# A change to a kernel

A Trainium2 kernel in raw Bass. Each change is traced through the code before it is run; then its result is given, and at the end why.

## The inputs

The reference program's inputs, by name, type and shape:

~~~text
x: float32 [4, 256, 512]
ctx_4096: float32 [4, 64, 512]
g_xattn: float32 [2]
g_ffn: float32 [2]
L0_xattn_Wq: float32 [512, 4096]
L0_xattn_bq: float32 [4096]
L0_xattn_Wkv: float32 [512, 2048]
L0_xattn_bkv: float32 [2048]
L0_xattn_Wo: float32 [4096, 512]
L0_xattn_bo: float32 [512]
L0_ffn_w_gate_up: float32 [2752, 512]
L0_ffn_w_down: float32 [512, 1376]
L1_xattn_Wq: float32 [512, 4096]
L1_xattn_Wk: float32 [512, 1024]
L1_xattn_Wv: float32 [512, 1024]
L1_xattn_Wo: float32 [4096, 512]
L1_xattn_q_norm_w: float32 [128]
L1_xattn_k_norm_w: float32 [128]
L1_ffn_base_W: float32 [512, 512]
L1_ffn_gate_W: float32 [28, 512]
L1_ffn_lora_A: float32 [28, 8, 512]
L1_ffn_lora_B: float32 [28, 512, 8]
~~~

## The kernel

This version passes the check below. Parts that the changes do not touch are left out, as marked.

~~~python
import concourse.bass as bass
from concourse import mybir
from contextlib import ExitStack
F32 = mybir.dt.float32
F32R = mybir.dt.float32r
ALU = mybir.AluOpType
ACT = mybir.ActivationFunctionType
AX = mybir.AxisListType
PART = 128
BATCH, SEQ, HID = 4, 256, 512
CTX = 64
CH = HID // PART
NT = BATCH * SEQ // PART
HD = 128
NKV = 8
GH = 4
# ... lines 17 to 19 left out
NEXP, RANK = 28, 8
LR = NEXP * RANK
LN_EPS, RMS_EPS = 1e-5, 1e-6
SCALE = float(HD) ** -0.5
LORA_SCALE = 16.0 / RANK
KVW = CH * 2 * HD
QW = GH * HID
def f(ap):
    return ap.bitcast(F32)
def mm3(pe, out, w, m, start, stop):
    pe.matmul(out, w[1], m[0], start=start, stop=False)
    pe.matmul(out, w[0], m[1], start=False, stop=False)
    return pe.matmul(out, w[0], m[0], start=False, stop=stop)
# ... lines 33 to 38 left out
        block.tensor(tensor)
def by_head(ap):
    return ap.rearrange("p (h n) -> p h n", h=GH)
class Kernel:
    pass
class LayerNorm:
    def __init__(self, k, sem):
        self.k = k
        self.stats, self.mv, self.ms, self.rstd, self.xn, self.turned, self.hi_done, self.split = (
            sem("ln_" + n) for n in ("stats", "mv", "ms", "rstd", "xn", "turned", "hi", "split"))
    def dve_stats(self, dve, c, t):
        k, m = self.k, NT * c + t
        dve.bn_stats(k.ln_st[:, t, :], k.x[:, t, :]).then_inc(self.stats, 1)
        dve.wait_ge(self.stats, m + 1)
        dve.bn_aggr(k.ln_mv[:, t, :], k.ln_st[:, t, :]).then_inc(self.mv, 1)
# ... lines 54 to 60 stand in the diff
        pool.wait_ge(self.ms, 2 * m + 2)
        pool.tensor_tensor(k.ln_nb[:, t:t + 1], k.ln_nb[:, t:t + 1], k.ln_rs[:, t:t + 1], ALU.mult).then_inc(self.rstd, 1)
    def act_norm(self, act, c, t):
        k, m = self.k, NT * c + t
# ... lines 65 to 71 stand in the diff
        pe.wait_ge(self.xn, m + 1)
        if m >= 2:
            pe.wait_ge(self.split, m - 1)
        for i in range(CH):
            last = pe.transpose(bank[:, i * PART:(i + 1) * PART], k.xn_tok[:, t % 2, i * PART:(i + 1) * PART], k.ident[:, :])
        last.then_inc(self.turned, 1)
    def act_hi(self, act, c, t, bank):
        k, m = self.k, NT * c + t
        act.wait_ge(self.turned, m + 1)
        act.activation(k.xnT[0][:, :, t * PART:(t + 1) * PART], bank.rearrange("p (c q) -> p c q", c=CH),
                       ACT.Copy).then_inc(self.hi_done, 1)
    def dve_lo(self, dve, c, t, bank):
        k, m = self.k, NT * c + t
        dve.wait_ge(self.hi_done, m + 1)
        dve.tensor_tensor(k.xnT[1][:, :, t * PART:(t + 1) * PART], bank.rearrange("p (c q) -> p c q", c=CH),
# ... lines 87 to 113 stand in the diff
    width = {"kv": KVW, "q": QW, "o": QW}
    arrived, hi_of, lo_of = {"kv": kv_in, "q": q_in, "o": o_in}, {"kv": kv_hi, "q": q_hi, "o": o_hi}, {"kv": kv_lo, "q": q_lo, "o": o_lo}
    def place(base, fill):
        if base is None:
            at = slot = HEAD_ORDER.index(fill)
        else:
            at, slot = base + ORDER.index(fill), HEAD + ORDER.index(fill)
        return at, k.bank[slot % 3]
    def steps_fills(s, nxt):
        return OWN_PREP.get(s, []) + (NEXT_PREP.get(s, []) if nxt else [])
    def wk_view(w, c, hp):
# ... lines 125 to 138 stand in the diff
        sp.dma_start(k.xn_tok[:, :, :].rearrange("p a b -> p (a b)"), k.d["ctxT"]).then_inc(in_ctx, 16)
        weights("kv")
        sp.dma_start(k.gate_raw[:, :], k.d["gates"].to_broadcast([PART, 4])).then_inc(in_small, 16)
        sp.dma_start(k.bo[:, :], k.d["bo"].to_broadcast([PART, HID])).then_inc(in_small, 16)
        sp.dma_start(k.normw[:, :], k.d["normw"]).then_inc(in_small, 16)
        weights("q")
        for i in range(4):
            sp.dma_start(k.x[:, 2 * i:2 * i + 2, :],
                         k.d["x"][i * 256:(i + 1) * 256, :].rearrange("(t p) c -> p t c", p=PART)).then_inc(in_x[i], 16)
        weights("o")
        with sp.Fori(1, NKV) as g:
            for kind in ("kv", "q", "o"):
                sp.wait_ge(lo_of[kind], g * CONV[kind])
                sp.dma_start(raw[kind][:, :], k.d["w0" + kind][bass.ts(g, PART), :]).then_inc(arrived[kind], 16)
        sp.wait_ge(kv_lo, NKV * CONV["kv"])
        k.ffn0_gate_up(sp, 0)
        sp.wait_ge(q_lo, NKV * CONV["q"])
        k.ffn0_down(sp, 0)
# ... lines 157 to 184 stand in the diff
                    ln.pool_rstd(pool, 1, t - 3)
                if isinstance(g, int) and g == 0:
                    pool.tensor_tensor(k.x[:, t, :], k.x[:, t, :], k.gbo[:, :], ALU.add).then_inc(bo_added, 1)
        pool.memset(k.ident[:, :], 0.0).then_inc(ident0, 1)
        pool.memset(k.minus_half[:, :], -0.5)
# ... lines 190 to 200 stand in the diff
            lo_piece("o", 0, i)
        pool.wait_ge(gbo_done, 1)
        pool.wait_ge(ln.xn, NT)
        body(0, True)
        with pool.Fori(1, NKV - 1) as g:
# ... lines 206 to 235 stand in the diff
            else:
                _, h, pr = fill
                r = slice(64 * (h % 2), 64 * (h % 2) + 64)
                for bp in range(2):
                    last = dve.tensor_tensor(k.VW[1][r, h // 2, 2 * pr + bp, :], bank[64 * bp:64 * bp + 64, :],
                                             f(k.VW[0][r, h // 2, 2 * pr + bp, :]), ALU.subtract)
            last.then_inc(prep_free, 1)
        def row_sums(g, t):
            dve.wait_ge(p_exp, NT * g + t + 1)
            dve.reciprocal(k.rinv0[:, t % 4, :], k.sum0[:, t % 2, :]).then_inc(p_rec, 1)
        def x_add(g, t):
            dve.wait_ge(o_full, NT * g + t + 1)
            if isinstance(g, int) and g == 0:
                dve.wait_ge(bo_added, t + 1)
            dve.scalar_tensor_tensor(out=k.x[:, t, :], in0=o_bank[t % 2], scalar=k.gate[:, 0:1],
                                     in1=k.x[:, t, :], op0=ALU.mult, op1=ALU.add).then_inc(x_done, 1)
        def body(g, nxt):
            base = HEAD + FILLS * g
            for s in range(NT + 3):
                n = NT * g + s
                if s >= 4:
                    x_add(g, s - 4)
                    if not nxt and s - 4 <= LN_TILES:
                        dve.wait_ge(x_done, n - 3)
# ... lines 260 to 280 stand in the diff
                    ln.dve_lo(dve, 1, s - 7, ln_bank(s - 7))
            x_add(g, NT - 1)
        def stats(t):
            dve.wait_ge(in_x[t // 2], 16)
# ... lines 285 to 315 stand in the diff
        body(NKV - 1, False)
        ln.dve_lo(dve, 1, LN_TILES, ln_bank(LN_TILES))
    def scalar(act):
        def prep(base, fill):
# ... lines 320 to 331 stand in the diff
            else:
                _, h, pr = fill
                r = slice(64 * (h % 2), 64 * (h % 2) + 64)
# ... lines 335 to 345 stand in the diff
                    act.activation(k.pT0[0][:, s % 2, :], pt_bank[:, 0:256], ACT.Copy).then_inc(pt_hi, 1)
                if s < NT:
# ... lines 348 to 356 stand in the diff
                    ln.act_hi(act, 1, s - 6, ln_bank(s - 6))
        act.wait_ge(in_small, 48)
# ... lines 359 to 369 stand in the diff
            ln.act_hi(act, 0, t, head_bank(t))
# ... lines 371 to 378 stand in the diff
        body(NKV - 1, False)
    def tensor(pe):
        def prep(base, fill, g):
            (at, bank), kind = place(base, fill), fill[0]
# ... lines 383 to 401 stand in the diff
                               [w[:, 2 * hp + h, c * PART:(c + 1) * PART] for w in wq4],
# ... lines 403 to 408 stand in the diff
                           [w[:, h, :] for w in wo4], True, True)
            last.then_inc(prep_full, 1)
        def body(g, first, nxt):
            base = HEAD + FILLS * g
            for s in range(NT + 3):
                n = NT * g + s
                for fill in OWN_PREP.get(s, []):
                    prep(base, fill, g)
                for fill in NEXT_PREP.get(s, []) if nxt else []:
                    prep(base, fill, g + 1)
                if s < NT:
                    if s == 0:
                        pe.wait_ge(prep_free, base)
                    if not (first and s < 2):
# ... lines 423 to 431 stand in the diff
                    if not (first and t == 0):
                        pe.wait_ge(pt_lo, n - 2)
                    for hp in range(2):
                        last = pe.transpose(pt_bank[:, hp * PART:(hp + 1) * PART],
                                            k.p0[:, t % 4, hp * PART:(hp + 1) * PART], k.ident[:, :])
                    last.then_inc(pt_full, 1)
                if s >= 3:
# ... lines 439 to 445 stand in the diff
                        pe.wait_ge(x_done, n - 4)
                    for hp in range(2):
                        last = mm3(pe, o_bank[t % 2], [w[:, t % 2, hp * PART:(hp + 1) * PART] for w in k.pT0],
                                   [w[:, hp, t // 2, :] for w in k.VW], hp == 0, hp == 1)
                    last.then_inc(o_full, 1)
                if not nxt and s == 6:
                    pe.wait_ge(prep_free, base + OWN)
# ... lines 453 to 466 stand in the diff
            body(g, False, True)
        body(NKV - 1, False, False)
    run(nc, sync, gpsimd, vector, scalar, tensor)
def ffn0_buffers(k, scope, sb, pair):
    k.raw_gu1 = sb(scope, "raw_gu1", [CH * 2 * PART])
    k.w_gu = [k.w_kv, pair(scope, "w_gu1", [CH * 2 * PART])]
    k.w_dn = pair(scope, "w_dn", [IC, HID])
    k.hT = pair(scope, "hT", [IC, 512])
    k.f_tanh, k.f_a, k.f_h = (sb(scope, n, [2, 512]) for n in ("f_tanh", "f_a", "f_h"))
def ffn0_loads(k, sem):
    k.gu_in = [sem(f"f0_gu_in{n}") for n in range(2)]
    k.gu_wlo, k.dn_in, k.dn_lo = sem("f0_gu_wlo"), [sem(f"f0_dn_in{n}") for n in range(3)], sem("f0_dn_lo")
    k.DN = [(k.raw_q, 0, 4), (k.raw_o, 4, 8), (k.raw_q, 8, 11)]
    def gate_up(sp, n):
# ... lines 481 to 484 left out
        sp.dma_start((k.raw_gu1 if n % 2 else k.raw_kv)[:, 0:w], k.d["w_gu"][:, i * 1024:i * 1024 + w]).then_inc(k.gu_in[n % 2], 16)
    def slices(i0, i1):
        full = min(i1, IC - 1) - i0
        return [(slice(0, PART), i0, full)] + ([(slice(0, ILAST), IC - 1, 1)] if i1 == IC else [])
    def down(sp, j):
        raw, i0, i1 = k.DN[j]
        if j == 2:
            sp.wait_ge(k.dn_lo, 4)
        for rows, i, n in slices(i0, i1):
            src = k.d["w_down"][i * PART:i * PART + rows.stop * n, :].rearrange("(n p) c -> p n c", n=n)
            dst = raw[rows, (i - i0) * HID:(i - i0 + n) * HID].rearrange("p (n c) -> p n c", n=n)
# ... lines 496 to 500 left out
    def w_hi(dve, n):
        raw, hi, _ = chunk(n)
        dve.wait_ge(k.gu_in[n % 2], 16 * (n // 2 + 1))
        dve.tensor_copy(hi, raw).then_inc(k.gu_whi, 1)
    def w_lo(eng, n):
        raw, hi, lo = chunk(n)
        eng.wait_ge(k.gu_whi, n + 1)
        eng.tensor_tensor(lo, raw, f(hi), ALU.subtract).then_inc(k.gu_wlo, 1)
    k.gu_whi = sem("f0_gu_whi")
    k.ffn0_gate_up, k.ffn0_down, k.ffn0_slices, k.ffn0_w_hi, k.ffn0_w_lo = gate_up, down, slices, w_hi, w_lo
def ffn0_phase(nc, k, sem, ln):
    gu_in, gu_wlo, dn_in, dn_lo, DN, dn_slices = k.gu_in, k.gu_wlo, k.dn_in, k.dn_lo, k.DN, k.ffn0_slices
    dn_hi = sem("f0_dn_hi")
    gu_full, tanh_done, a_done, h_done = sem("f0_gu_full"), sem("f0_tanh"), sem("f0_a"), sem("f0_h")
    h_hi, h_lo, o_full, x_done = sem("f0_h_hi"), sem("f0_h_lo"), sem("f0_o_full"), sem("f0_x_done")
# ... lines 516 to 520 left out
    def width(i):
# ... lines 522 to 528 left out
    with nc.Block() as block:
# ... lines 530 to 542 left out
        def _(pool):
            def dn(i):
                j, p = i // 4, slice(0, width(i))
                raw, i0, _ = DN[j]
                pool.wait_ge(dn_hi, j + 1)
                pool.tensor_tensor(k.w_dn[1][p, i, :], raw[p, (i - i0) * HID:(i - i0 + 1) * HID],
                                   f(k.w_dn[0][p, i, :]), ALU.subtract).then_inc(dn_lo, 1)
            for n, (half, i) in enumerate(STEPS):
# ... lines 551 to 558 left out
                pool.tensor_tensor(k.hT[1][p, i, :], k.f_h[p, n % 2, :], f(k.hT[0][p, i, :]), ALU.subtract).then_inc(h_lo, 1)
# ... lines 560 to 564 left out
        def _(dve):
            def dn(j):
                raw, i0, i1 = DN[j]
# ... lines 568 to 574 left out
            for n, (half, i) in enumerate(STEPS):
# ... lines 576 to 582 left out
                dve.scalar_tensor_tensor(out=k.f_a[p, s, :], in0=k.f_tanh[p, s, :], scalar=1.0, in1=gate_bank[s][p, :],
                                         op0=ALU.add, op1=ALU.mult).then_inc(a_done, 1)
# ... lines 585 to 587 left out
                dve.scalar_tensor_tensor(out=k.f_h[p, s, :], in0=k.f_a[p, s, :], scalar=0.5, in1=up_bank[s][p, :],
                                         op0=ALU.mult, op1=ALU.mult).then_inc(h_done, 1)
# ... lines 590 to 593 left out
                if i == IC - 1:
                    for j in range(4):
                        dve.wait_ge(o_full, 4 * half + j + 1)
                        t = 4 * half + j
                        dve.scalar_tensor_tensor(out=k.x[:, t, :], in0=o_bank[j][:, :], scalar=k.gate[:, 2:3],
                                                 in1=k.x[:, t, :], op0=ALU.mult, op1=ALU.add).then_inc(x_done, 1)
                        dve.wait_ge(x_done, t + 1)
# ... lines 601 to 607 left out
        def _(act):
            def hi(n):
# ... lines 610 to 612 left out
                act.activation(k.hT[0][p, i, :], k.f_h[p, n % 2, :], ACT.Copy).then_inc(h_hi, 1)
            for n, (half, i) in enumerate(STEPS):
                p = slice(0, width(i))
                act.wait_ge(gu_full, n + 1)
                act.activation(k.f_tanh[p, n % 2, :], gate_bank[n % 2][p, :], ACT.Tanh, scale=0.5).then_inc(tanh_done, 1)
# ... lines 618 to 627 left out
        def _(pe):
            for n, (half, i) in enumerate(STEPS):
# ... lines 630 to 641 left out
                if i == IC - 1:
                    if half == 0:
                        pe.wait_ge(dn_lo, IC)
                    for j in range(4):
# ... lines 646 to 653 left out
                        last.then_inc(o_full, 1)
# ... lines 655 to 657 left out
def attn1_loads(k, sem):
    k.a1_in = {kind: sem("a1_in_" + kind) for kind in ("kv", "q", "o")}
    raw = {"kv": k.raw_kv[:, 0:KVW], "q": k.raw_q[:, :], "o": k.raw_o[:, :]}
    def load(sp, kind):
        sp.dma_start(raw[kind], k.d["w1" + kind][0:PART, :]).then_inc(k.a1_in[kind], 16)
    def split_kv(dve):
        dve.wait_ge(k.a1_in["kv"], 16)
        dve.tensor_copy(k.w_kv[0][:, :], raw["kv"]).then_inc(k.a1_kv_whi, 1)
        dve.wait_ge(k.a1_kv_whi, 1)
        dve.tensor_tensor(k.w_kv[1][:, :], raw["kv"], f(k.w_kv[0][:, :]), ALU.subtract).then_inc(k.a1_kv_wlo, 2)
    k.a1_kv_whi, k.a1_kv_wlo = sem("a1_kv_whi"), sem("a1_kv_wlo")
    k.attn1_load, k.attn1_split_kv = load, split_kv
def attn1_buffers(k, scope, sb, pair):
    k.w_q, k.w_o = pair(scope, "w1q", [CH, GH * HD]), pair(scope, "w1o", [GH, HID])
# ... lines 672 to 680 left out
    k.ssq, k.rq, k.mx, k.nb, k.rs, k.rinv = (sb(scope, n, [2 * GH]) for n in ("ssq", "rq", "mx", "nb", "rs", "rinv"))
def attn1_phase(nc, k, sem, ln):
# ... lines 683 to 686 left out
    kv_full, kv_hi, kv_split, cx_full, cx_hi, cx_split = sems("kv_full", "kv_hi", "kv_split", "cx_full", "cx_hi", "cx_split")
# ... lines 688 to 693 left out
    s_full, mx_ready, nb_ready, exp_done, rinv_ready, p_scaled, stats_set, p_scaled_pool = sems(
        "s_full", "mx", "nb", "exp", "rinv", "p_scaled", "stats_set", "p_scaled_pool")
    CONV = {"kv": 2, "q": 4, "o": 4}
# ... lines 697 to 700 left out
    ctx4 = [w[:, :].rearrange("p (c n) -> p c n", c=CH) for w in k.ctxT]
# ... lines 702 to 706 left out
    raw = {"kv": k.raw_kv, "q": k.raw_q, "o": k.raw_o}
    arrived = k.a1_in
# ... lines 709 to 711 left out
    def y_bank(b, kind, j=0):
# ... lines 713 to 715 left out
    def x_bank(b, kind, j=0):
# ... lines 717 to 739 left out
    with nc.Block() as block:
# ... lines 741 to 794 left out
        def _(dve):
# ... lines 796 to 942 left out
            def own_lo(kind):
                dve.wait_ge(whi[kind], 1)
                dve.tensor_tensor(flat[kind][1][:, :], raw[kind][:, 0:cols[kind]], f(flat[kind][0][:, :]),
                                  ALU.subtract).then_inc(wlo[kind], CONV[kind])
# ... lines 947 to 951 left out
        def _(act):
# ... lines 953 to 966 left out
            def body(g, first, nxt):
                for b in range(BATCH):
# ... lines 969 to 1008 left out
                    for j, (tile, hp) in enumerate(PAIRS):
                        act.wait_ge(nb_ready, 4 * n + j + 1)
                        for h in (2 * hp, 2 * hp + 1):
                            i = tile * GH + h
                            last = act.activation(k.p1[:, tile, h, :], s_pair(j)[:, h % 2, :], ACT.Exp,
                                                  bias=k.nb[:, i:i + 1], scale=k.rq[:, i:i + 1],
# ... lines 1015 to 1031 left out
        def _(pe):
# ... lines 1033 to 1089 left out
            def body(g, first, nxt):
                for b in range(BATCH):
# ... lines 1092 to 1100 left out
                            last = mm3(pe, y_bank(b, "kv")[:, tile * 256:tile * 256 + 256],
                                       [w[:, c, t * PART:(t + 1) * PART] for w in k.xnT],
                                       [w[:, c, :] for w in w_kv3], c == 0, c == CH - 1)
# ... lines 1104 to 1156 left out
                    if prev:
                        if b == 1:
                            pe.wait_ge(o_wlo, CONV["o"] * (g + 1))
# ... lines 1160 to 1176 left out
def ffn1_loads(k, sem):
    k.f1_in = {kind: sem("f1_in_" + kind) for kind in ("kv", "q", "o")}
    def load(sp, kind):
        done = k.f1_in[kind]
        if kind == "kv":
            sp.dma_start(k.raw_kv[:, 0:CH * (LR + NEXP)], k.d["w_ag"]).then_inc(done, 16)
        elif kind == "q":
            sp.dma_start(k.raw_q[:, :], k.d["w_base"]).then_inc(done, 16)
        else:
            sp.dma_start(k.raw_o[:, 0:HID], k.d["w_b"][0:PART, :]).then_inc(done, 16)
            sp.dma_start(k.raw_o[0:LR - PART, HID:2 * HID], k.d["w_b"][PART:LR, :]).then_inc(done, 16)
    def split_ag(dve):
        raw = k.raw_kv[:, 0:CH * (LR + NEXP)].rearrange("p (c n) -> p c n", c=CH)
        hi, lo = [w[:, :].rearrange("p (c n) -> p c n", c=CH)[:, :, 0:LR + NEXP] for w in k.w_kv]
        dve.wait_ge(k.f1_in["kv"], 16)
        dve.tensor_copy(hi, raw).then_inc(k.ag_hi, 1)
        dve.wait_ge(k.ag_hi, 1)
        dve.tensor_tensor(lo, raw, f(hi), ALU.subtract).then_inc(k.ag_lo, 1)
    k.ag_hi, k.ag_lo, k.ag_pad = sem("f1_ag_hi"), sem("f1_ag_lo"), sem("f1_ag_pad")
# ... lines 1196 to 1202 left out
    k.gap, k.eg, k.pr = sb(scope, "gap", [2, 1]), sb(scope, "eg", [2, 1]), sb(scope, "pr", [2, 4])
# ... lines 1204 to 1206 left out
def ffn1_phase(nc, k, sem, ln):
    def sems(*names):
        return [sem("f1_" + n) for n in names]
    w_in, b_in = k.f1_in["q"], k.f1_in["o"]
    w_hi, w_lo, b_hi, b_lo = sems("w_hi", "w_lo", "b_hi", "b_lo")
    ag_full, ag_out, o_full, t_full, t_hi, t_lo, x_done, stored = sems(
# ... lines 1213 to 1217 left out
    with nc.Block() as block:
        @block.sync
        def _(sp):
            for t in range(NT):
                sp.wait_ge(x_done, t + 1)
# ... lines 1223 to 1226 left out
        def _(pool):
            pool.iota(k.iota_i[:, :], pattern=[[1, NEXP]], base=0, channel_multiplier=0).then_inc(iota_i, 1)
            pool.wait_ge(b_hi, 1)
            pool.tensor_tensor(k.w_b[1][:, 0, :], k.raw_o[:, 0:HID], f(k.w_b[0][:, 0, :]), ALU.subtract)
            pool.tensor_tensor(k.w_b[1][0:R1, 1, :], k.raw_o[0:R1, HID:2 * HID], f(k.w_b[0][0:R1, 1, :]),
                               ALU.subtract).then_inc(b_lo, 1)
# ... lines 1233 to 1235 left out
        def _(dve):
# ... lines 1237 to 1244 left out
            dve.tensor_tensor(k.w_base[1][:, :, :], raw_base, f(k.w_base[0][:, :, :]), ALU.subtract).then_inc(w_lo, 1)
            dve.wait_ge(b_in, 32)
            dve.tensor_copy(k.w_b[0][:, 0, :], k.raw_o[:, 0:HID])
            dve.tensor_copy(k.w_b[0][0:R1, 1, :], k.raw_o[0:R1, HID:2 * HID]).then_inc(b_hi, 1)
# ... lines 1249 to 1252 left out
            for s in range(NT + 2):
# ... lines 1254 to 1256 left out
                if s < NT:
# ... lines 1258 to 1276 left out
                    dve.tensor_tensor(k.hg[:, u, :].rearrange("p (e r) -> p e r", r=RANK),
                                      k.ag[:, u, 0:LR].rearrange("p (e r) -> p e r", r=RANK),
                                      k.gm[:, u, :].unsqueeze(2).to_broadcast([PART, NEXP, RANK]),
                                      ALU.mult).then_inc(hg_done, 1)
                if 1 <= s <= NT:
# ... lines 1282 to 1284 left out
                    dve.tensor_tensor(k.hgT[1][0:R1, u, 1, :], t_bank[u][0:R1, PART:2 * PART],
                                      f(k.hgT[0][0:R1, u, 1, :]), ALU.subtract).then_inc(t_lo, 1)
                if s >= 2:
                    t = s - 2
                    dve.wait_ge(o_full, t + 1)
                    dve.scalar_tensor_tensor(out=k.x[:, t, :], in0=o_bank[t % 3][:, :], scalar=k.gate[:, 3:4],
                                             in1=k.x[:, t, :], op0=ALU.mult, op1=ALU.add).then_inc(x_done, 1)
        @block.scalar
        def _(act):
            for s in range(NT + 1):
# ... lines 1295 to 1300 left out
                if s < NT:
# ... lines 1302 to 1304 left out
                    act.activation(k.ag[:, s % 2, :], ag_bank[s % 2][:, 0:256], ACT.Copy).then_inc(ag_out, 1)
                    act.wait_ge(t_gap, s + 1)
                    act.activation(k.eg[:, s % 2, :], k.gap[:, s % 2, :], ACT.Exp).then_inc(exp_done, 1)
                if s >= 1:
# ... lines 1309 to 1311 left out
                    act.activation(k.hgT[0][0:R1, u, 1, :], t_bank[u][0:R1, PART:2 * PART], ACT.Copy).then_inc(t_hi, 1)
        @block.tensor
        def _(pe):
            pe.wait_ge(k.ag_pad, 1)
            for s in range(NT + 2):
# ... lines 1317 to 1319 left out
                if s < NT:
# ... lines 1321 to 1331 left out
                    if s >= 3:
                        pe.wait_ge(x_done, s - 2)
# ... lines 1334 to 1336 left out
                if 1 <= s <= NT:
# ... lines 1338 to 1343 left out
                    pe.transpose(t_bank[u][:, 0:PART], k.hg[:, u, 0:PART], k.ident[:, :])
                    pe.transpose(t_bank[u][0:R1, PART:2 * PART], k.hg[:, u, PART:LR], k.ident[:, :]).then_inc(t_full, 1)
                if s >= 2:
# ... lines 1347 to 1349 left out
                    pe.wait_ge(t_lo, t + 1)
                    mm3(pe, o_bank[t % 3][:, :], [w[:, t % 2, 0, :] for w in k.hgT], [w[:, 0, :] for w in k.w_b], False, False)
                    mm3(pe, o_bank[t % 3][:, :], [w[0:R1, t % 2, 1, :] for w in k.hgT],
                        [w[0:R1, 1, :] for w in k.w_b], False, True).then_inc(o_full, 1)
def build(nc, d, out, phases=("attn0", "ffn0", "attn1", "ffn1")):
    k = Kernel()
    k.d = d
    with ExitStack() as stack:
        def sem(name):
            return stack.enter_context(nc.semaphore(name))
        def sb(scope, name, shape, dtype=F32):
            return scope.enter_context(nc.sbuf_tensor(name, [PART] + shape, dtype))
        def pair(scope, name, shape):
            return [sb(scope, name + part, shape, F32R) for part in ("_hi", "_lo")]
# ... lines 1364 to 1371 stand in the diff
        k.raw_q, k.raw_o = sb(stack, "raw_q", [GH * HID]), sb(stack, "raw_o", [GH * HID])
        k.raw_kv = sb(stack, "raw_kv", [CH * 2 * HD + GH + 2])
        k.psum = stack.enter_context(nc.psum_tensor("psum", [PART, 8 * 512], F32))
        k.bank = [k.psum[:, n * 512:(n + 1) * 512] for n in range(8)]
        k.out = out
        k.ln_st, k.ln_mv, k.ln_rs = sb(stack, "ln_st", [NT, 6]), sb(stack, "ln_mv", [NT, 2]), sb(stack, "ln_rs", [NT])
        k.ln_nb = sb(stack, "ln_nb", [NT])
        k.w_kv = pair(stack, "w_kv", [KVW])
        k.xn_tok = sb(stack, "xn_tok", [2, HID])
        ln = LayerNorm(k, sem)
        ffn0_loads(k, sem)
        attn1_loads(k, sem)
        ffn1_loads(k, sem)
        if "attn0" in phases:
# ... lines 1386 to 1398 stand in the diff
        if "ffn0" in phases:
            with ExitStack() as scope:
                ffn0_buffers(k, scope, sb, pair)
                ffn0_phase(nc, k, sem, ln)
        if "attn1" in phases:
            with ExitStack() as scope:
                attn1_buffers(k, scope, sb, pair)
                attn1_phase(nc, k, sem, ln)
        if "ffn1" in phases:
            with ExitStack() as scope:
                ffn1_buffers(k, scope, sb, pair)
                ffn1_phase(nc, k, sem, ln)
                return
        done = sem("out_done")
# ... lines 1413 to 1417 left out
def layouts(inputs):
# ... lines 1419 to 1422 left out
    def by_group(w):
        return np.ascontiguousarray(w.reshape(NKV, GH, HD, w.shape[1]).transpose(0, 2, 1, 3)).reshape(NKV * HD, -1)
    def kv_by_group(wk, wv):
        w = np.stack([wk, wv], 0).reshape(2, CH, PART, NKV, HD)
# ... lines 1427 to 1470 left out
~~~

## The check

Each version is built for the chip and then run in the instruction-level simulator with its race detector on. The run must end, and the outputs must be finite and agree with the reference within bounds. A version can fail by a data race, a semaphore race, a deadlock, NaN or inf, wrong values, a read of memory that it has not written, or a refusal by the build. The simulator fills memory that was never written with NaN and refuses most reads of bytes that still belong to an earlier tile. The race detector takes semaphore waits and drains, with what follows from them, as order. Queue order serves between TensorE's matmuls and transposes, except in the row-tile case below; on another engine it does not order a compute instruction's write after an earlier compute instruction's read, whatever the distance. It also counts as data races, when nothing orders them, two engines on one PSUM bank and 32-partition quadrant, reads included; two matmuls from different row tiles of one tiling mode into one bank and quadrant; and two Pool instructions in which different Q7 cores both read or both write the same 16 partitions, the cores being counted from each operand's start partition. A wait on an engine's compute instruction covers its earlier compute instructions. Most reads of SBUF or PSUM bytes last written under another tensor's name are refused, padding included.

## Change 1, to the kernel above

~~~diff
--- before.py
+++ after.py
@@ -54,7 +54,7 @@
     def pool_rstd(self, pool, c, t):
         k, m = self.k, NT * c + t
         pool.wait_ge(self.mv, m + 1)
-        pool.tensor_scalar(k.ln_rs[:, t:t + 1], k.ln_mv[:, t, 1:2], LN_EPS, None, ALU.add)
+        pool.tensor_scalar(k.ln_rs[:, t:t + 1], k.ln_mv[:, t, 1:2], LN_EPS, float(HD) if c == 0 else 1.0, ALU.add, ALU.mult)
         pool.tensor_scalar(k.ln_nb[:, t:t + 1], k.ln_mv[:, t, 0:1], -1.0, None, ALU.mult).then_inc(self.ms, 1)
         pool.wait_ge(self.ms, 2 * m + 1)
         pool.tensor_tensor(k.ln_rs[:, t:t + 1], k.ln_rs[:, t:t + 1], k.minus_half[:, 0:1], ALU.pow).then_inc(self.ms, 1)
@@ -65,7 +65,8 @@
         act.wait_ge(self.rstd, m + 1)
         if m >= 2:
             act.wait_ge(self.turned, m - 1)
-        act.activation(k.xn_tok[:, t % 2, :], k.x[:, t, :], ACT.Identity, bias=k.ln_nb[:, t:t + 1],
+        n = HID - 1 if c == 0 else HID
+        act.activation(k.xn_tok[:, t % 2, 0:n], k.x[:, t, 0:n], ACT.Identity, bias=k.ln_nb[:, t:t + 1],
                        scale=k.ln_rs[:, t:t + 1]).then_inc(self.xn, 1)
     def pe_turn(self, pe, c, t, bank):
         k, m = self.k, NT * c + t
@@ -87,27 +88,29 @@
                           f(k.xnT[0][:, :, t * PART:(t + 1) * PART]), ALU.subtract).then_inc(self.split, 1)
 def attn0_phase(nc, k, sem, ln):
     in_ctx, in_x, in_small = sem("in_ctx"), [sem(f"in_x{t}") for t in range(4)], sem("in_small")
-    ident0, ident, gates, ones_set, gbo_done, ctx_hi, ctx_lo, bo_added = (
-        sem(n) for n in ("ident0", "ident", "gates", "ones_set", "gbo", "ctx_hi", "ctx_lo", "bo_added"))
-    kv_in, q_in, o_in, kv_hi, q_hi, o_hi, kv_lo, q_lo, o_lo, bqr_hi, bqr_lo, bias_in, bqk_zero = (
-        sem("a0_" + n) for n in ("kv_in", "q_in", "o_in", "kv_hi", "q_hi", "o_hi", "kv_lo", "q_lo", "o_lo",
-                                 "bqr_hi", "bqr_lo", "bias_in", "bqk_zero"))
-    prep_full, prep_hi, prep_free, s_full, s_max, nb_ready, p_exp, p_rec, p_ready, pt_full, pt_hi, pt_lo, o_full, x_done = (
-        sem("a0_" + n) for n in ("prep_full", "prep_hi", "prep_free", "s_full", "s_max", "nb", "p_exp", "p_rec",
+    ident0, ident, gates, gbo_done, ctx_hi, ctx_lo, xn_one, bo_added = (
+        sem(n) for n in ("ident0", "ident", "gates", "gbo", "ctx_hi", "ctx_lo", "xn_one", "bo_added"))
+    kv_in, q_in, o_in, kv_hi, q_hi, o_hi, kv_lo, q_lo, o_lo, bias_in = (
+        sem("a0_" + n) for n in ("kv_in", "q_in", "o_in", "kv_hi", "q_hi", "o_hi", "kv_lo", "q_lo", "o_lo", "bias_in"))
+    q_row_set, q_shifted = sem("a0_q_row_set"), sem("a0_q_shifted")
+    prep_full, prep_hi, prep_free, s_full, nb_ready, p_exp, p_rec, p_ready, pt_full, pt_hi, pt_lo, o_full, x_done = (
+        sem("a0_" + n) for n in ("prep_full", "prep_hi", "prep_free", "s_full", "nb", "p_exp", "p_rec",
                                  "p_ready", "pt_full", "pt_hi", "pt_lo", "o_full", "x_done"))
-    NEXT_PREP = {6: [("kv",)], 8: [("wk", 0), ("wk", 1), ("wk", 2), ("bq",)], 9: [("wk", 3), ("wk", 4), ("vw", 0, 0)],
-                 10: [("wk", 5), ("wk", 6), ("wk", 7), ("vw", 1, 0)]}
-    OWN_PREP = {0: [("vw", 2, 0), ("vw", 3, 0)], 1: [("vw", 0, 1)], 3: [("vw", 1, 1)], 4: [("vw", 2, 1)], 5: [("vw", 3, 1)]}
+    OWN_PREP = {0: [("vw", 0, 0), ("vw", 1, 0)], 1: [("vw", 2, 0)], 2: [("vw", 3, 0)], 3: [("vw", 0, 1)],
+                4: [("vw", 1, 1)], 5: [("vw", 2, 1)], 6: [("vw", 3, 1)]}
+    NEXT_PREP = {7: [("kv", 0), ("kv", 1)], 8: [("wk", 0), ("wk", 1), ("wk", 2)], 9: [("wk", 3), ("wk", 4), ("wk", 5)],
+                 10: [("wk", 6), ("wk", 7)]}
     ORDER = sum(OWN_PREP.values(), []) + sum(NEXT_PREP.values(), [])
     FILLS, OWN = len(ORDER), sum(map(len, OWN_PREP.values()))
     HEAD = FILLS - OWN
     LN_TILES = 4
-    HEAD_ORDER = [("kv",), ("bq",)] + [("wk", j) for j in range(8)] + [("vw", 0, 0), ("vw", 1, 0)]
-    FREE0 = 2
+    HEAD_ORDER = [("kv", 0), ("kv", 1)] + [("wk", j) for j in range(8)]
     CONV = {"kv": 2, "q": 4, "o": 4}
+    LAST = slice(HID - 1, HID)
     wq4, wo4 = [by_head(w[:, :]) for w in k.w_q], [by_head(w[:, :]) for w in k.w_o]
     wkv4 = [w[:, :].rearrange("p (c n) -> p c n", c=CH) for w in k.w_kv]
     ctx4 = [w[:, :].rearrange("p (c n) -> p c n", c=CH) for w in k.ctxT]
+    raw_q4 = by_head(k.raw_q[:, :])
     s_bank, pt_bank, o_bank = [k.bank[3], k.bank[4]], k.bank[5], [k.bank[6], k.bank[7]]
     raw = {"kv": k.raw_kv, "q": k.raw_q, "o": k.raw_o}
     wts = {"kv": k.w_kv, "q": k.w_q, "o": k.w_o}
@@ -125,14 +128,20 @@
         return w[:, c, :, 2 * hp:2 * hp + 2, :].rearrange("p b h k -> p h b k")
     def wk_bank(bank):
         return bank.rearrange("p (h b k) -> p h b k", h=2, b=BATCH)
-    def bq_bank(bank, h):
-        return bank[32 * h:32 * h + 1, 0:BATCH * CTX].rearrange("p (b k) -> p b k", b=BATCH)
     def head_bank(t):
         return (s_bank + o_bank)[t % 4]
     def ln_bank(t):
         return k.bank[t % 2]
     def spread(stat):
         return stat.unsqueeze(2).to_broadcast([PART, GH, CTX])
+    def piece(kind, i):
+        n = width[kind] // CONV[kind]
+        return slice(i * n, (i + 1) * n)
+    def bias_copy(eng):
+        return eng.tensor_copy(k.bias[:, :], k.raw_kv[:, KVW + GH:KVW + GH + 2])
+    def q_last_row(eng):
+        eng.tensor_scalar(k.q_last[:, :].unsqueeze(2), raw_q4[:, :, LAST], -1.0, None, ALU.mult)
+        return eng.tensor_copy(raw_q4[:, :, LAST], k.raw_kv[:, KVW:KVW + GH].unsqueeze(2))
     def sync(sp):
         def weights(kind):
             sp.dma_start(raw[kind][:, :], k.d["w0" + kind][0:PART, :]).then_inc(arrived[kind], 16)
@@ -157,28 +166,52 @@
         sp.wait_ge(o_lo, NKV * CONV["o"])
         k.ffn0_down(sp, 1)
     def gpsimd(pool):
+        def hi_piece(kind, i):
+            s = piece(kind, i)
+            return pool.tensor_copy(wts[kind][0][:, s], raw[kind][:, s]).then_inc(hi_of[kind], 1)
         def lo_piece(kind, g, i):
-            n = width[kind] // CONV[kind]
-            if i == 0:
-                pool.wait_ge(hi_of[kind], g + 1)
-            s = slice(i * n, (i + 1) * n)
+            s = piece(kind, i)
+            pool.wait_ge(hi_of[kind], CONV[kind] * g + i + 1)
             pool.tensor_tensor(wts[kind][1][:, s], raw[kind][:, s], f(wts[kind][0][:, s]), ALU.subtract).then_inc(lo_of[kind], 1)
-        def bq_rows(g):
-            pool.wait_ge(bqr_hi, g + 1)
-            pool.tensor_tensor(by_head(k.bq_rep[1][:, :]), k.bias[:, 0:GH].unsqueeze(2).to_broadcast([PART, GH, 32]),
-                               by_head(f(k.bq_rep[0][:, :])), ALU.subtract).then_inc(bqr_lo, 1)
+        def next_ready(g, t):
+            if t == 0:
+                pool.wait_ge(kv_in, 16 * g + 16)
+                pool.wait_ge(q_in, 16 * g + 16)
+                pool.wait_ge(prep_free, HEAD + FILLS * (g - 1))
+            elif 2 <= t < 6:
+                pool.wait_ge(q_shifted, CONV["q"] * g + t - 1)
+            elif t == 6:
+                pool.wait_ge(o_in, 16 * g + 16)
+                pool.wait_ge(prep_full, HEAD + FILLS * (g - 1) + ORDER.index(("vw", 1, 1)) + 1)
+            elif t == 7:
+                pool.wait_ge(prep_full, HEAD + FILLS * (g - 1) + ORDER.index(("vw", 3, 1)) + 1)
+        def next_split(g, t):
+            if t == 0:
+                bias_copy(pool).then_inc(bias_in, 1)
+                q_last_row(pool).then_inc(q_row_set, 1)
+                hi_piece("kv", 0)
+                hi_piece("kv", 1)
+            elif t == 1:
+                lo_piece("kv", g, 0)
+                lo_piece("kv", g, 1)
+            elif t < 6:
+                hi_piece("q", t - 2)
+                lo_piece("q", g, t - 2)
+            else:
+                heads = (0, 1) if t == 6 else (2, 3)
+                for h in heads:
+                    hi_piece("o", h)
+                for h in heads:
+                    lo_piece("o", g, h)
         def body(g, nxt):
-            sched = {1: [("kv", 0)], 2: [("kv", 1)], 3: [("q", 0)], 4: [("q", 1), ("q", 2)], 5: [("q", 3), ("o", 0)],
-                     6: [("o", 1), ("o", 2)], 7: [("o", 3)]}
             for t in range(NT):
+                if nxt:
+                    next_ready(g + 1, t)
                 pool.wait_ge(p_rec, NT * g + t + 1)
                 p = by_head(k.p0[:, t % 4, :])
                 pool.tensor_tensor(p, p, spread(k.rinv0[:, t % 4, :]), ALU.mult).then_inc(p_ready, 1)
                 if nxt:
-                    for kind, i in sched.get(t, []):
-                        lo_piece(kind, g + 1, i)
-                    if t == 2:
-                        bq_rows(g + 1)
+                    next_split(g + 1, t)
                 elif t == 2:
                     k.ffn0_w_lo(pool, 0)
                 elif t >= 3:
@@ -190,11 +223,11 @@
         pool.wait_ge(ident0, 1)
         pool.affine_select(out=k.ident[:, :], in_=k.ident[:, :], compare_op=ALU.not_equal, fill=1.0,
                            base=0, pattern=[[-1, PART]], channel_multiplier=1).then_inc(ident, 1)
-        pool.memset(f(k.bqk[:, :, :, :]), 0.0).then_inc(bqk_zero, 1)
         pool.wait_ge(ctx_hi, 1)
         pool.tensor_tensor(k.ctxT[1][:, :], k.xn_tok[:, :, :].rearrange("p a b -> p (a b)"), f(k.ctxT[0][:, :]),
                            ALU.subtract).then_inc(ctx_lo, 1)
-        bq_rows(0)
+        pool.wait_ge(ctx_lo, 1)
+        pool.memset(k.xn_tok[:, :, LAST], SCALE).then_inc(xn_one, 1)
         for t in range(NT):
             ln.pool_rstd(pool, 0, t)
         for i in range(CONV["o"]):
@@ -206,30 +239,34 @@
             body(g, True)
         body(NKV - 1, False)
     def vector(dve):
-        def conv(kind, g):
-            dve.wait_ge(arrived[kind], 16 * g + 16)
-            if kind == "kv":
-                dve.tensor_copy(k.bias[:, :], k.raw_kv[:, KVW:KVW + GH + 2]).then_inc(bias_in, 1)
-            dve.tensor_copy(wts[kind][0][:, :], raw[kind][:, 0:width[kind]]).then_inc(hi_of[kind], 1)
-            if kind == "kv":
-                dve.wait_ge(bias_in, g + 1)
-                dve.tensor_copy(by_head(k.bq_rep[0][:, :]),
-                                k.bias[:, 0:GH].unsqueeze(2).to_broadcast([PART, GH, 32])).then_inc(bqr_hi, 1)
-        def own_lo(kind, pieces):
-            dve.wait_ge(hi_of[kind], 1)
-            dve.tensor_tensor(wts[kind][1][:, :], raw[kind][:, 0:width[kind]], f(wts[kind][0][:, :]),
-                              ALU.subtract).then_inc(lo_of[kind], pieces)
+        def head_kv():
+            dve.wait_ge(kv_in, 16)
+            bias_copy(dve).then_inc(bias_in, 1)
+            dve.tensor_copy(k.w_kv[0][:, :], k.raw_kv[:, 0:KVW]).then_inc(kv_hi, CONV["kv"])
+            dve.wait_ge(kv_hi, CONV["kv"])
+            dve.tensor_tensor(k.w_kv[1][:, :], k.raw_kv[:, 0:KVW], f(k.w_kv[0][:, :]), ALU.subtract).then_inc(kv_lo, CONV["kv"])
+        def head_q():
+            dve.wait_ge(q_in, 16)
+            q_last_row(dve).then_inc(q_row_set, 1)
+            dve.wait_ge(q_row_set, 1)
+            for h in range(GH):
+                last = dve.tensor_scalar(raw_q4[:, h, 0:HID - 1], raw_q4[:, h, 0:HID - 1], k.q_last[:, h:h + 1], None, ALU.add)
+            last.then_inc(q_shifted, CONV["q"])
+            dve.wait_ge(q_shifted, CONV["q"])
+            dve.tensor_copy(k.w_q[0][:, :], k.raw_q[:, :]).then_inc(q_hi, CONV["q"])
+            dve.wait_ge(q_hi, CONV["q"])
+            dve.tensor_tensor(k.w_q[1][:, :], k.raw_q[:, :], f(k.w_q[0][:, :]), ALU.subtract).then_inc(q_lo, CONV["q"])
+        def head_o_hi():
+            dve.wait_ge(o_in, 16)
+            dve.tensor_copy(k.w_o[0][:, :], k.raw_o[:, :]).then_inc(o_hi, CONV["o"])
         def prep(base, fill):
             (at, bank), kind = place(base, fill), fill[0]
             dve.wait_ge(prep_hi, at + 1)
             if kind == "kv":
-                for j in range(2):
-                    last = dve.scalar_tensor_tensor(
-                        out=k.kvT[1][:, j, :], in0=bank[:, j * 256:(j + 1) * 256], scalar=k.bias[:, GH + j:GH + j + 1],
-                        in1=f(k.kvT[0][:, j, :]), op0=ALU.add, op1=ALU.subtract)
-            elif kind == "bq":
-                for h in range(GH):
-                    last = dve.tensor_tensor(k.bqk[32:33, :, h, :], bq_bank(bank, h), f(k.bqk[0:1, :, h, :]), ALU.subtract)
+                j = fill[1]
+                last = dve.scalar_tensor_tensor(
+                    out=k.kvT[1][:, j, :], in0=bank[:, 0:BATCH * CTX], scalar=k.bias[:, j:j + 1],
+                    in1=f(k.kvT[0][:, j, :]), op0=ALU.add, op1=ALU.subtract)
             elif kind == "wk":
                 c, hp = divmod(fill[1], 2)
                 last = dve.tensor_tensor(wk_view(k.WK[1], c, hp), wk_bank(bank), f(wk_view(k.WK[0], c, hp)), ALU.subtract)
@@ -260,21 +297,22 @@
                         ln.dve_stats(dve, 1, s - 4)
                 if 1 <= s <= NT:
                     row_sums(g, s - 1)
+                fills = steps_fills(s, nxt)
+                if s == 0:
+                    for fill in fills:
+                        prep(base, fill)
                 if s < NT:
                     dve.wait_ge(s_full, n + 1)
-                    dve.tensor_reduce(k.mx0[:, s % 2, :], by_head(s_bank[s % 2][:, 0:GH * CTX]), AX.X, ALU.max)\
-                       .then_inc(s_max, 1)
-                    dve.wait_ge(s_max, n + 1)
-                    dve.tensor_scalar(k.nb0[:, s % 2, :], k.mx0[:, s % 2, :], -SCALE, None, ALU.mult).then_inc(nb_ready, 1)
-                for fill in steps_fills(s, nxt):
-                    prep(base, fill)
+                    dve.tensor_reduce(k.nb0[:, s % 2, :], by_head(s_bank[s % 2][:, 0:GH * CTX]), AX.X, ALU.max,
+                                      negate=True).then_inc(nb_ready, 1)
+                if s > 0:
+                    for fill in fills:
+                        prep(base, fill)
                 if 2 <= s < NT + 2:
                     t = s - 2
                     dve.wait_ge(pt_hi, n - 1)
                     dve.tensor_tensor(k.pT0[1][:, t % 2, :], pt_bank[:, 0:256], f(k.pT0[0][:, t % 2, :]),
                                       ALU.subtract).then_inc(pt_lo, 1)
-                if nxt and s in (1, 3, 5):
-                    conv({1: "kv", 3: "q", 5: "o"}[s], g + 1)
                 if not nxt and s == 1:
                     k.ffn0_w_hi(dve, 0)
                 if not nxt and s >= 7:
@@ -285,31 +323,22 @@
             ln.dve_stats(dve, 0, t)
         dve.wait_ge(in_ctx, 16)
         dve.tensor_copy(k.ctxT[0][:, :], k.xn_tok[:, :, :].rearrange("p a b -> p (a b)")).then_inc(ctx_hi, 1)
-        conv("kv", 0)
-        own_lo("kv", CONV["kv"])
-        dve.memset(k.ones_f[:, :], 1.0).then_inc(ones_set, 1)
-        conv("q", 0)
-        own_lo("q", CONV["q"])
-        dve.wait_ge(ones_set, 1)
-        dve.tensor_copy(k.ones[:, :], k.ones_f[:, :])
+        head_kv()
+        head_q()
         dve.wait_ge(in_small, 48)
         dve.scalar_tensor_tensor(out=k.qkw[:, :], in0=k.normw[:, 0:1], scalar=float(HD) ** 0.5, in1=k.normw[:, 1:2],
                                  op0=ALU.mult, op1=ALU.mult)
-        dve.wait_ge(bqk_zero, 1)
-        prep(None, ("kv",))
-        stats(0)
-        stats(1)
-        prep(None, ("bq",))
-        stats(2)
+        prep(None, ("kv", 0))
+        prep(None, ("kv", 1))
+        for t in range(3):
+            stats(t)
         for t in range(NT):
             if t + 3 < NT:
                 stats(t + 3)
             ln.dve_lo(dve, 0, t, head_bank(t))
             prep(None, ("wk", t))
             if t == 5:
-                conv("o", 0)
-        prep(None, ("vw", 0, 0))
-        prep(None, ("vw", 1, 0))
+                head_o_hi()
         body(0, True)
         with dve.Fori(1, NKV - 1) as g:
             body(g, True)
@@ -320,12 +349,9 @@
             (at, bank), kind = place(base, fill), fill[0]
             act.wait_ge(prep_full, at + 1)
             if kind == "kv":
-                for j in range(2):
-                    last = act.activation(k.kvT[0][:, j, :], bank[:, j * 256:(j + 1) * 256], ACT.Identity,
-                                          bias=k.bias[:, GH + j:GH + j + 1])
-            elif kind == "bq":
-                for h in range(GH):
-                    last = act.activation(k.bqk[0:1, :, h, :], bq_bank(bank, h), ACT.Copy)
+                j = fill[1]
+                last = act.activation(k.kvT[0][:, j, :], bank[:, 0:BATCH * CTX], ACT.Identity,
+                                      bias=k.bias[:, j:j + 1])
             elif kind == "wk":
                 c, hp = divmod(fill[1], 2)
                 last = act.activation(wk_view(k.WK[0], c, hp), wk_bank(bank), ACT.Copy)
@@ -335,11 +361,18 @@
                 for bp in range(2):
                     last = act.activation(k.VW[0][r, h // 2, 2 * pr + bp, :], bank[64 * bp:64 * bp + 64, :], ACT.Copy)
             last.then_inc(prep_hi, 1)
+        def q_shift(g, h):
+            if h == 0:
+                act.wait_ge(q_row_set, g + 1)
+            act.activation(raw_q4[:, h, 0:HID - 1], raw_q4[:, h, 0:HID - 1], ACT.Identity,
+                           bias=k.q_last[:, h:h + 1]).then_inc(q_shifted, 1)
         def body(g, nxt):
             base = HEAD + FILLS * g
             for s in range(NT + 3):
                 n = NT * g + s
                 for fill in steps_fills(s, nxt):
+                    if fill[0] == "kv" and fill[1] == 0:
+                        act.wait_ge(bias_in, g + 2)
                     prep(base, fill)
                 if 2 <= s < NT + 2:
                     act.wait_ge(pt_full, n - 1)
@@ -348,9 +381,11 @@
                     act.wait_ge(nb_ready, n + 1)
                     for h in range(GH):
                         last = act.activation(k.p0[:, s % 4, h * CTX:(h + 1) * CTX],
-                                              s_bank[s % 2][:, h * CTX:(h + 1) * CTX], ACT.Exp, scale=SCALE,
+                                              s_bank[s % 2][:, h * CTX:(h + 1) * CTX], ACT.Exp,
                                               bias=k.nb0[:, s % 2, h:h + 1], accum_out=k.sum0[:, s % 2, h:h + 1])
                     last.then_inc(p_exp, 1)
+                if nxt and 1 <= s <= GH:
+                    q_shift(g + 1, s - 1)
                 if not nxt and 5 <= s <= LN_TILES + 5:
                     ln.act_norm(act, 1, s - 5)
                 if not nxt and s >= 6:
@@ -359,11 +394,10 @@
         act.activation(k.gate[:, :], k.gate_raw[:, :], ACT.Tanh).then_inc(gates, 1)
         act.wait_ge(gates, 1)
         act.activation(k.gbo[:, :], k.bo[:, :], ACT.Copy, scale=k.gate[:, 0:1]).then_inc(gbo_done, 1)
-        act.wait_ge(bqk_zero, 1)
         act.wait_ge(bias_in, 1)
-        prep(None, ("kv",))
-        prep(None, ("bq",))
-        act.wait_ge(ctx_lo, 1)
+        prep(None, ("kv", 0))
+        prep(None, ("kv", 1))
+        act.wait_ge(xn_one, 1)
         ln.act_norm(act, 0, 0)
         ln.act_norm(act, 0, 1)
         for t in range(NT):
@@ -371,8 +405,6 @@
             prep(None, ("wk", t))
             if t + 2 < NT:
                 ln.act_norm(act, 0, t + 2)
-        prep(None, ("vw", 0, 0))
-        prep(None, ("vw", 1, 0))
         body(0, True)
         with act.Fori(1, NKV - 1) as g:
             body(g, True)
@@ -383,19 +415,16 @@
             if not (isinstance(at, int) and at < 3):
                 pe.wait_ge(prep_free, at - 2)
             if kind == "kv":
-                pe.wait_ge(kv_lo, CONV["kv"] * (g + 1))
-                for j in range(2):
-                    for c in range(CH):
-                        last = mm3(pe, bank[:, j * 256:(j + 1) * 256], [w[:, c, j * HD:(j + 1) * HD] for w in wkv4],
-                                   [w[:, c, :] for w in ctx4], c == 0, c == CH - 1)
-            elif kind == "bq":
-                pe.wait_ge(prep_free, place(base, ("kv",))[0] + 1)
-                pe.wait_ge(bqr_lo, g + 1)
-                last = mm3(pe, bank[:, 0:256], [w[:, :] for w in k.bq_rep], [w[:, 0, :] for w in k.kvT], True, True)
+                j = fill[1]
+                if j == 0:
+                    pe.wait_ge(kv_lo, CONV["kv"] * (g + 1))
+                for c in range(CH):
+                    last = mm3(pe, bank[:, 0:BATCH * CTX], [w[:, c, j * HD:(j + 1) * HD] for w in wkv4],
+                               [w[:, c, :] for w in ctx4], c == 0, c == CH - 1)
             elif kind == "wk":
                 c, hp = divmod(fill[1], 2)
                 if fill[1] == 0:
-                    pe.wait_ge(prep_free, place(base, ("kv",))[0] + 1)
+                    pe.wait_ge(prep_free, place(base, ("kv", 0))[0] + 1)
                     pe.wait_ge(q_lo, CONV["q"] * (g + 1))
                 for h in range(2):
                     last = mm3(pe, bank[:, h * 256:(h + 1) * 256],
@@ -403,6 +432,8 @@
                                [w[:, 0, :] for w in k.kvT], True, True)
             else:
                 _, h, pr = fill
+                if (h, pr) == (0, 0):
+                    pe.wait_ge(prep_free, place(base, fill)[0] - HEAD + 2)
                 if pr == 0:
                     pe.wait_ge(o_lo, CONV["o"] * g + h + 1)
                 last = mm3(pe, bank, [w[:, 1, pr * PART:(pr + 1) * PART] for w in k.kvT],
@@ -423,9 +454,9 @@
                         pe.wait_ge(p_exp, n - 1)
                     S, b = s_bank[s % 2][:, 0:GH * CTX], s // 2
                     for c in range(CH):
-                        mm3(pe, S, [w[:, c, s * PART:(s + 1) * PART] for w in k.xnT],
-                            [w[:, c, b, :, :] for w in k.WK], c == 0, False)
-                    pe.matmul(S, k.ones[:, :], k.bqk[:, b, :, :], start=False, stop=True).then_inc(s_full, 1)
+                        last = mm3(pe, S, [w[:, c, s * PART:(s + 1) * PART] for w in k.xnT],
+                                   [w[:, c, b, :, :] for w in k.WK], c == 0, c == CH - 1)
+                    last.then_inc(s_full, 1)
                 if 2 <= s < NT + 2:
                     t = s - 2
                     pe.wait_ge(p_ready, n - 1)
@@ -439,7 +470,7 @@
                     t = s - 3
                     pe.wait_ge(pt_lo, n - 2)
                     if t == 0:
-                        pe.wait_ge(prep_free, base + FREE0)
+                        pe.wait_ge(prep_free, base + OWN // 2)
                     if t == 4:
                         pe.wait_ge(prep_free, base + OWN)
                     if not (first and t < 2):
@@ -453,14 +484,12 @@
                 if not nxt and s >= 6:
                     ln.pe_turn(pe, 1, s - 6, ln_bank(s - 6))
         pe.wait_ge(ctx_lo, 1)
-        prep(None, ("kv",), 0)
-        prep(None, ("bq",), 0)
+        prep(None, ("kv", 0), 0)
+        prep(None, ("kv", 1), 0)
         pe.wait_ge(ident, 1)
         for t in range(NT):
             ln.pe_turn(pe, 0, t, head_bank(t))
             prep(None, ("wk", t), 0)
-        prep(None, ("vw", 0, 0), 0)
-        prep(None, ("vw", 1, 0), 0)
         pe.wait_ge(ln.split, NT)
         body(0, True, True)
         with pe.Fori(1, NKV - 1) as g:
@@ -1364,8 +1393,7 @@
         k.x = sb(stack, "x", [NT, HID])
         k.ctxT = pair(stack, "ctxT", [CH * BATCH * CTX])
         k.xnT = pair(stack, "xnT", [CH, BATCH * SEQ])
-        k.ident, k.ones_f = sb(stack, "ident", [PART]), sb(stack, "ones_f", [PART])
-        k.ones = sb(stack, "ones", [PART], F32R)
+        k.ident = sb(stack, "ident", [PART])
         k.minus_half = sb(stack, "minus_half", [16])
         k.gate_raw, k.gate = sb(stack, "gate_raw", [4]), sb(stack, "gate", [4])
         k.normw, k.qkw = sb(stack, "normw", [2]), sb(stack, "qkw", [1])
@@ -1386,13 +1414,12 @@
             with ExitStack() as scope:
                 k.bo, k.gbo = sb(scope, "bo", [HID]), sb(scope, "gbo", [HID])
                 k.w_q, k.w_o = pair(scope, "w0q", [QW]), pair(scope, "w0o", [QW])
-                k.bias, k.bq_rep = sb(scope, "bias", [GH + 2]), pair(scope, "bq_rep", [PART])
-                k.bqk = sb(scope, "bqk", [BATCH, GH, CTX], F32R)
+                k.bias, k.q_last = sb(scope, "bias", [2]), sb(scope, "q_last", [GH])
                 k.kvT = pair(scope, "kvT0", [2, BATCH * CTX])
                 k.WK = pair(scope, "WK", [CH, BATCH, GH, CTX])
                 k.VW = pair(scope, "VW", [GH // 2, BATCH, HID])
                 k.p0 = sb(scope, "p0", [4, GH * CTX])
-                k.mx0, k.nb0, k.sum0 = (sb(scope, n, [2, GH]) for n in ("mx0", "nb0", "sum0"))
+                k.nb0, k.sum0 = (sb(scope, n, [2, GH]) for n in ("nb0", "sum0"))
                 k.rinv0 = sb(scope, "rinv0", [4, GH])
                 k.pT0 = pair(scope, "pT0", [2, 2 * PART])
                 attn0_phase(nc, k, sem, ln)
~~~

### Trace

1. The hunks, in order.
   - `pool_rstd`: `ln_rs` also gets a factor HD when c is 0.
   - `act_norm`: writes 511 of 512 columns of `xn_tok` when c is 0.
   - Semaphores and schedules: `bq`, `ones` and `s_max` names go; `xn_one`, `q_row_set`, `q_shifted` come; `OWN_PREP`, `NEXT_PREP` and `HEAD_ORDER` change.
   - Helpers: `bq_bank` goes; `piece`, `bias_copy`, `q_last_row` come (`raw_q`, `raw_kv`, `q_last`, `bias`).
   - Pool: the group g+1 conversions move to `next_ready`/`next_split`; `xn_tok[:, :, LAST]` is set by memset.
   - DVE: `head_kv`, `head_q`, `head_o_hi`; a negated max into `nb0`; fills split per `kv` half.
   - ACT: `q_shift`, exp without scale, a `bias_in` wait.
   - PE: `kv` in two fills, a wait before `vw`, `FREE0` becomes `OWN // 2`, the `ones` matmul goes.
   - Buffers: `ones`, `ones_f`, `bq_rep`, `bqk`, `mx0` go; `q_last` comes; `bias` shrinks to two columns.

2. Arithmetic. `ln_rs` becomes ((var + eps) * 128)^-0.5, which is rstd * SCALE, so columns 0 to 510 of xn carry SCALE. A normalised row sums to zero, so the last xn is minus the sum of the others. Subtracting the last q weight from the other 511 and placing the q bias at index 511 against a constant SCALE gives SCALE * (q + bias). The exp may then drop `scale=SCALE`, and the negated maximum serves as its bias. The identity holds.

3. Who writes column 511 of `xn_tok` before the transpose reads it? `pool.wait_ge(ctx_hi, 1)`, then `pool.wait_ge(ctx_lo, 1)`, then the memset, cover both readers of the context data. ACT has `act.wait_ge(xn_one, 1)` before `act_norm(act, 0, 0)`, and PE waits on `xn` from ACT. In phase c = 1 all 512 columns are written. Closed.

4. Slots. OWN is 8, NEXT is 10, so FILLS = 18 and HEAD = 10. Slot modulo 3 is stable because 18 is a multiple of 3. Fill `at` waits for `prep_free` at `at - 2`, meaning fills up to `at - 3`, the previous user of the bank, are free. For g = 0 the base is 10: ("vw",0,0) waits for 10 - 10 + 2 = 2, the two `kv` fills. `S` waits for 10, all of `WK`. For g = 7 the base is 136. Output t = 0 waits for base + 4, the four pr = 0 fills; t = 4 waits for base + 8. Those counts fit.

5. Last body, g = 7, s = 6: can `pe.wait_ge(prep_free, base + OWN)` stick? PE issues ("vw",3,1) at the start of s = 6; it needs only base + 5, released by DVE at s = 4. ACT takes the fill at the start of its s = 6. DVE reaches it after `s_full` for s = 6, which PE issues before the wait. No cycle.

6. `w_o` overwritten too early? At t = 6, `next_ready(g + 1, 6)` waits for `prep_full` of HEAD + 18g + 5 + 1, past ("vw",0,1) and ("vw",1,1), the last readers of heads 0 and 1. At t = 7 it waits for +8. Each `o` piece is 2048 / 4 = 512 columns, one head. `kvT` is rewritten only after a later `prep_full`, and matmuls complete in program order. Closed.

7. Head part, `raw_kv`. `head_kv` runs `bias_copy`, the hi copy, then the subtraction with `.then_inc(kv_lo, CONV["kv"])`, so `kv_lo` becomes 2. Then `head_q` waits for `q_in` 16 and calls `q_last_row(dve)`, which reads `k.raw_kv[:, KVW:KVW + GH]`, columns 1024 to 1027. Who may refill these meanwhile? The sync loop, first trip g = 1: `sp.wait_ge(lo_of[kind], g * CONV[kind])` is `kv_lo >= 2`, and then `sp.dma_start(raw[kind][:, :], ...)` writes all 1030 columns of `raw_kv`. The old code copied all GH + 2 bias columns into `k.bias` before `kv_lo`, so its release came after the last read.

8. Is there another order between that DMA and the read? On SP, the q, x and o loads are issued earlier on the queue, yet nothing makes SP wait for them or for `q_row_set`. The Trainium skill's DMA page says completion is not FIFO per issuing engine, and ordering comes from completion semaphores. DVE waits on `q_in`, not on anything that holds this DMA back. The `kv_lo` increment sits on an instruction before the read, so it cannot cover it. The read and the DMA write of group 1 are unordered on every schedule; if the DMA lands first, group 0 also gets group 1's q bias.

9. Does the steady state share it? In `next_split`, t = 0 runs `q_last_row(pool)` and t = 1 runs `lo_piece("kv", ...)`, which increments `kv_lo` on Pool after the read. A wait on an engine's compute instruction covers its earlier compute instructions, so the release is late enough there.

10. `q_last_row` itself. The first instruction reads `raw_q4[:, :, LAST]` into `q_last`; the next writes `raw_q4[:, :, LAST]` with no wait between. Does queue order close it? On an engine other than TensorE it does not order a write after an earlier read under the detector. Nothing else lies between the two, so this is a second unordered pair, on DVE in the head and on Pool for groups 1 to 7. The shift of columns 0 to 510 does wait for `q_row_set`, so `q_last` itself is ready.

11. Remaining operands. `raw_q4[:, :, LAST]` and the unsqueezed sources are [128, 4, 1], legal on DVE and Pool, all in SBUF. `q_shift` on ACT works in place in SBUF. `act.wait_ge(bias_in, g + 2)` matches one increment per group. Before overwriting `bias`, Pool waits for `prep_free` of HEAD + 18(g - 1), past the previous `kv` fills. Space shrinks. No refusal shows.

12. Forecast. Two unordered pairs stand in the first group: the write of the last q column against the read just before it, and the reload of `raw_kv` against the bias read in `head_q`. Both are present on every schedule and are met before any output is compared. A data race is expected.

Verdict before the run: it fails with a data race (chance of passing: 4 in 100).

### Result

The version failed with a data race.

~~~text
RaceCondition: Single-core race (core 0)
READ(raw_kv) without proper synchronization with prior op WRITE(raw_kv) that updates a0_kv_in to 32, but this READ only waited on a0_kv_in >= 16. The prior op is SDMA packets on HWDGE queue of SP (qSPDynamicHW) engines 0,1,2,3,4,5,6,7,8,9,10,11,12,13,14,15 (#11 on engine 0).
Prior Instruction I-77 :  SP DMACopy out=[dt.float32@raw_kv_set:[[1030, 128], [1, 1030]], R64[SP_bcreg0_lo:SP_bcreg0_hi]] in=[dt.float32@in_w0kv_set:R[SP_tmp_75][[1030, 128], [1, 1030]], R64[SP_bcreg0_lo:SP_bcreg0_hi]] queue=qSPDynamicHW mode=Copy oob_is_err=True cce_op=AluOpType.bypass single_packet=False ant_dge_precooked=True  update:S[a0_kv_in]+=16
Current Instruction I-419 : DVE TensorCopy out=[dt.float32@raw_q_set+511:[[2048, 128], [512, 4]]] in=[dt.float32@raw_kv_set+1024:[[1030, 128], [1, 4]]]  update:S[a0_q_row_set]++1
~~~

## Trying a fix

Steps 7 and 8 found it: DMA I-77 (`a0_kv_in` to 32) overwrites `raw_kv` while DVE I-419, likewise `head_q`'s copy from column 1024, has only `a0_kv_in >= 16`. Holding the reload on `q_row_set` supplies the release; step 10's unwaited `raw_q` overwrite gets its own semaphore.

~~~diff
--- before.py
+++ after.py
@@ -93,5 +93,5 @@
     kv_in, q_in, o_in, kv_hi, q_hi, o_hi, kv_lo, q_lo, o_lo, bias_in = (
         sem("a0_" + n) for n in ("kv_in", "q_in", "o_in", "kv_hi", "q_hi", "o_hi", "kv_lo", "q_lo", "o_lo", "bias_in"))
-    q_row_set, q_shifted = sem("a0_q_row_set"), sem("a0_q_shifted")
+    q_saved, q_row_set, q_shifted = sem("a0_q_saved"), sem("a0_q_row_set"), sem("a0_q_shifted")
     prep_full, prep_hi, prep_free, s_full, nb_ready, p_exp, p_rec, p_ready, pt_full, pt_hi, pt_lo, o_full, x_done = (
         sem("a0_" + n) for n in ("prep_full", "prep_hi", "prep_free", "s_full", "nb", "p_exp", "p_rec",
@@ -140,6 +140,7 @@
     def bias_copy(eng):
         return eng.tensor_copy(k.bias[:, :], k.raw_kv[:, KVW + GH:KVW + GH + 2])
-    def q_last_row(eng):
-        eng.tensor_scalar(k.q_last[:, :].unsqueeze(2), raw_q4[:, :, LAST], -1.0, None, ALU.mult)
+    def q_last_row(eng, g):
+        eng.tensor_scalar(k.q_last[:, :].unsqueeze(2), raw_q4[:, :, LAST], -1.0, None, ALU.mult).then_inc(q_saved, 1)
+        eng.wait_ge(q_saved, g + 1)
         return eng.tensor_copy(raw_q4[:, :, LAST], k.raw_kv[:, KVW:KVW + GH].unsqueeze(2))
     def sync(sp):
@@ -157,4 +158,5 @@
         weights("o")
         with sp.Fori(1, NKV) as g:
+            sp.wait_ge(q_row_set, g)
             for kind in ("kv", "q", "o"):
                 sp.wait_ge(lo_of[kind], g * CONV[kind])
@@ -189,5 +191,5 @@
             if t == 0:
                 bias_copy(pool).then_inc(bias_in, 1)
-                q_last_row(pool).then_inc(q_row_set, 1)
+                q_last_row(pool, g).then_inc(q_row_set, 1)
                 hi_piece("kv", 0)
                 hi_piece("kv", 1)
@@ -248,5 +250,5 @@
         def head_q():
             dve.wait_ge(q_in, 16)
-            q_last_row(dve).then_inc(q_row_set, 1)
+            q_last_row(dve, 0).then_inc(q_row_set, 1)
             dve.wait_ge(q_row_set, 1)
             for h in range(GH):
~~~

The reload of group g now follows g increments of `q_row_set`, so the bias read is complete. The next increment needs that reload, hence no semaphore race; the first needs only the q load issued before the loop, hence no deadlock. `q_saved` counts one per group and orders the column's overwrite after its read on DVE and Pool. One semaphore is added while the change removes more than it adds. The remaining risk is a hidden fault in the new schedule. Chance of passing: 85 in 100.

The patched version passed the check.

The run confirms that the two orders together pass. Neither was tested alone, so the need for `q_saved` is not proven, and the patched version was not run on a chip. The patch cures the reload race. I-419 is itself `head_q`'s copy from column 1024, not a read beside it. In the head it gives up overlap: group 1's `kv` reload now follows the q load. "The first needs only the q load" is too narrow: DVE also waits for `in_ctx` and `kv_in`, both loaded before the loop.

## Why change 1 failed

The rule that decides the case is the check's: a wait on an engine's compute instruction covers that engine's earlier compute instructions, never its later ones. A refill of a staging buffer is therefore safe only if an increment that it waits for comes with or after the last read, or if another order puts it after that read. Before the change, `conv("kv", 0)` copied the bias columns ahead of `own_lo`, which posted `kv_lo`.

A run on the chip could be harmed: the DMA page of the Trainium skill makes completion semaphores the ordering, so group 0 may receive group 1's q bias if the load lands first.

The trace in hindsight. Steps 7 and 8 decided it and hold. The result settles that the reload and the bias read are unordered.

Step 5 misdates one release: `prep_free` reaches base + 5 when DVE frees ("vw",0,1), the fifth fill in `ORDER`, at s = 3, not at s = 4; its conclusion that there is no cycle stands.

Step 10's second pair, the read and then the write of `raw_q4[:, :, LAST]` back to back on one engine, was not reported; the failing run stopped at the other pair. By the check's rule on a write after an earlier read it was unordered. The patched version puts `eng.wait_ge(q_saved, g + 1)` between the two, on DVE in the head and on Pool for the later groups, so no run shows that pair alone.

To carry over. When a change moves a read of a staging buffer to a later helper, check that some increment which the next DMA into that buffer waits for still comes with or after the last read, edge columns included. It may be the old increment or, as in the patch, that of a second semaphore.
